# A change to a kernel

A Trainium2 kernel in raw Bass. Each change is traced through the code before it is run; then its result is given, and at the end why.

## The inputs

From the reference program:

~~~python
kernel_name = 'mk_conv_seq_d1_conv_nhwc64_d2a6d4'
_drawn_inputs = setup_inputs
def setup_inputs(seed: int = 0):
    np.random.seed(seed)
    _w = jnp.asarray
    def _rec_inputs():
        import jax
        import jax.numpy as jnp
        _gk = jax.random.key(seed)
        x = -7.109e-05 + 0.9999 * jax.random.normal(jax.random.fold_in(_gk, 1), (64, 128, 128, 64), jnp.float32)
        return x
    x = _rec_inputs()
    def _L0_conv_setup():
        import jax, jax.numpy as jnp
        import numpy as np
        B, H, W, C = (64, 128, 128, 64)
        BN_EPS = 0.001
        key = jax.random.key(seed)
        ks = jax.random.split(key, 12)
        u = lambda k, shape: jax.random.uniform(k, shape, jnp.float32, -0.05, 0.05)
        return {'x': jax.random.normal(ks[0], (B, H, W, C), jnp.float32), 'gamma': jnp.ones((C,), jnp.float32), 'beta': jnp.zeros((C,), jnp.float32), 'moving_mean': jax.random.normal(ks[1], (C,), jnp.float32) * 0.1, 'moving_var': jnp.ones((C,), jnp.float32) + jax.random.uniform(ks[2], (C,), jnp.float32) * 0.1, 'Wq': u(ks[3], (C, C)), 'bq': jnp.zeros((C,), jnp.float32), 'Wk': u(ks[4], (C, C)), 'bk': jnp.zeros((C,), jnp.float32), 'Wv': u(ks[5], (C, C)), 'bv': jnp.zeros((C,), jnp.float32), 'Wo': u(ks[6], (C, C)), 'bo': jnp.zeros((C,), jnp.float32)}
    _L0_conv_all = _L0_conv_setup()
    _L0_conv_in = {k: v for k, v in _L0_conv_all.items() if k in ('gamma', 'beta', 'moving_mean', 'moving_var', 'Wq', 'bq', 'Wk', 'bk', 'Wv', 'bv', 'Wo', 'bo', )}
    del _L0_conv_all
    return {
        "x": x,
        "L0_conv_gamma": _L0_conv_in["gamma"],
        "L0_conv_beta": _L0_conv_in["beta"],
        "L0_conv_moving_mean": _L0_conv_in["moving_mean"],
        "L0_conv_moving_var": _L0_conv_in["moving_var"],
        "L0_conv_Wq": _L0_conv_in["Wq"],
        "L0_conv_bq": _L0_conv_in["bq"],
        "L0_conv_Wk": _L0_conv_in["Wk"],
        "L0_conv_bk": _L0_conv_in["bk"],
        "L0_conv_Wv": _L0_conv_in["Wv"],
        "L0_conv_bv": _L0_conv_in["bv"],
        "L0_conv_Wo": _L0_conv_in["Wo"],
        "L0_conv_bo": _L0_conv_in["bo"],
    }
def setup_inputs(seed=0):
    import zlib
    import numpy as np
    out = dict(_drawn_inputs(seed))
    spreads = {'L0_conv_gamma': (1.0, 0.2),
     'L0_conv_beta': (0.0, 0.1),
     'L0_conv_bq': (0.0, 0.8),
     'L0_conv_bk': (0.0, 0.8),
     'L0_conv_bv': (0.0, 0.348),
     'L0_conv_bo': (0.0, 0.1)}
    factors = {'L0_conv_moving_var': 4.037, 'L0_conv_Wq': 8.0, 'L0_conv_Wk': 8.0, 'L0_conv_Wv': 7.619}
    for name, (base, spread) in spreads.items():
        noise = np.random.default_rng([zlib.crc32(name.encode()), seed]).standard_normal(out[name].shape)
        drawn = base * np.exp(spread * noise) if base else spread * noise
        out[name] = jnp.asarray(drawn.astype(out[name].dtype))
    for name, factor in factors.items():
        out[name] = (out[name] * factor).astype(out[name].dtype)
    return out
~~~

## The kernel

This version passes the check below.

~~~python
from contextlib import ExitStack
import concourse.bass as bass
from concourse import mybir
F32 = mybir.dt.float32
F32R = mybir.dt.float32r
ALU = mybir.AluOpType
ACT = mybir.ActivationFunctionType
AX_X = mybir.AxisListType.X
BN_EPS = 0.001
GROUP = 4
RING = 4
DMA_INC = 16
def build(nc: bass.Bass, x, gamma, beta, mean, var, wq, bq, wk, bk, wv, bv, wo, bo, out):
    B, H, W, C = x.shape
    PAIRS = GROUP // 2
    N = B * H // GROUP
    VW = C + 2
    SCALE = float(C) ** -0.5
    assert W == 128 and 2 * C == 128 and N % RING == 0 and N >= 3 * RING
    x_groups = x.rearrange("b h w c -> (b h) w c").rearrange("(g s) w c -> g w s c", s=GROUP)
    out_groups = out.rearrange("b h w c -> (b h) w c").rearrange("(g s) w c -> g w s c", s=GROUP)
    with ExitStack() as ctx:
        def sb(name, shape, dtype=F32):
            return ctx.enter_context(nc.sbuf_tensor(name, shape, dtype))
        def psum(name):
            return ctx.enter_context(nc.psum_tensor(name, [128, 512], F32))
        def sem(name):
            return ctx.enter_context(nc.semaphore(name))
        def sem_ring(name):
            return [sem(f"{name}{i}") for i in range(RING)]
        x_in = sb("x_in", [128, RING, GROUP, C])
        xT = sb("xT", [128, 2, PAIRS, W])
        xT_high = sb("xT_high", [128, 2, PAIRS, W], F32R)
        xT_low = sb("xT_low", [128, 2, PAIRS, W], F32R)
        gT = sb("gT", [128, PAIRS, W])
        v_aug = sb("v_aug", [128, RING, GROUP, VW])
        probs = sb("probs", [128, GROUP, W])
        probsT = sb("probsT", [128, 2, GROUP, W])
        row_max = sb("row_max", [128, RING, GROUP])
        top = sb("top", [128, RING, GROUP])
        neg_top = sb("neg_top", [128, RING, GROUP])
        inv_sum = sb("inv_sum", [128, RING, GROUP])
        attn = sb("attn", [128, RING, GROUP, C])
        resid = sb("resid", [128, RING, GROUP, C])
        y = sb("y", [128, RING, GROUP, C])
        ident = sb("ident", [128, 128])
        w_g = sb("w_g", [128, 2, C])
        w_g_high = sb("w_g_high", [128, 2, C], F32R)
        w_g_low = sb("w_g_low", [128, 2, C], F32R)
        w_v = sb("w_v", [128, 2, C + 1])
        g_bias = sb("g_bias", [128, 1])
        t_bias = sb("t_bias", [128, 1])
        a_row = sb("a_row", [128, C])
        r_row = sb("r_row", [128, C])
        w_raw = sb("w_raw", [C, 4, C])
        w_fold = sb("w_fold", [C, 3, C])
        w_foldT = sb("w_foldT", [C, 3, 2, C])
        norm_col = sb("norm_col", [C, 4])
        norm_row = sb("norm_row", [128, 5, C])
        bias_col = sb("bias_col", [C, 3])
        bias_fold = sb("bias_fold", [C, 3])
        bias_wide = sb("bias_wide", [C, 2, 128])
        ab_col = sb("ab_col", [C, 2])
        b_row = sb("b_row", [128, C])
        col_tmp = sb("col_tmp", [C, 3])
        row_tmp = sb("row_tmp", [128, 3, C])
        turns_ps, g_ps, v_ps, probsT_ps = (psum(n) for n in ("turns_ps", "g_ps", "v_ps", "probsT_ps"))
        xT_ps = attn_ps = turns_ps
        score_ps = [ctx.enter_context(nc.psum_tensor(f"score_ps{i}", [128, 2, 512], F32)) for i in range(2)]
        x_loaded = sem_ring("x_loaded")
        y_stored = sem_ring("y_stored")
        xT_made = sem_ring("xT_made")
        g_made = sem_ring("g_made")
        v_made = sem_ring("v_made")
        scores_made = sem_ring("scores_made")
        probsT_made = sem_ring("probsT_made")
        attn_made = sem_ring("attn_made")
        xT_kept = sem_ring("xT_kept")
        xT_rounded = sem_ring("xT_rounded")
        xT_split = sem_ring("xT_split")
        max_found = sem_ring("max_found")
        top_found = sem_ring("top_found")
        neg_top_found = sem_ring("neg_top_found")
        sum_inverted = sem_ring("sum_inverted")
        attn_kept = sem_ring("attn_kept")
        g_kept = sem_ring("g_kept")
        v_kept = sem_ring("v_kept")
        probs_found = sem_ring("probs_found")
        probsT_kept = sem_ring("probsT_kept")
        x_scaled = sem_ring("x_scaled")
        resid_found = sem_ring("resid_found")
        y_found = sem_ring("y_found")
        params_loaded = sem("params_loaded")
        pool_const = sem("pool_const")
        dve_setup = sem("dve_setup")
        pe_setup = sem("pe_setup")
        act_setup = sem("act_setup")
        COL_VAR, ROW_VAR, FOLDED, TRANSPOSED, BIASED, WIDE, DVE_READY = 1, 2, 23, 24, 25, 26, 37
        PARAM_DMAS = 4 + 4 + 5 + 3
        class Turn:
            def __init__(self, eng, r, dma):
                self.r = r
                self.uses = {k: eng.snap(r + k) if k else r for k in range(-1, 3)}
                self.dma = {k: eng.snap((r + k) * DMA_INC) for k in range(-1, 3)} if dma else {}
        def uses(r, n):
            k = n // RING + 1
            return r + k if isinstance(r, int) else r.uses[k]
        def dma_uses(r, n):
            k = n // RING + 1
            return DMA_INC * (r + k) if isinstance(r, int) else r.dma[k]
        def group(r, n):
            return (r if isinstance(r, int) else r.r) * RING + n
        def parts(n):
            return n % RING
        block = ctx.enter_context(nc.Block())
        def pipeline(eng, step, dma=False):
            for t in range(-2, 2 * RING):
                step(0, t, True)
            with eng.Fori(2, N // RING - 1) as r:
                turn = Turn(eng, r, dma)
                for t in range(RING):
                    step(turn, t, False)
            for t in range(RING + 2):
                step(N // RING - 1, t, True)
        def exists(r, n, peeled):
            return not peeled or 0 <= group(r, n) < N
        @block.sync
        def _(sp):
            for i, w in enumerate((wq, wk, wv, wo)):
                sp.dma_start(w_raw[:, i, :], w).then_inc(params_loaded, DMA_INC)
            for i, v in enumerate((gamma, beta, mean, var)):
                sp.dma_start(norm_col[:, i:i + 1], v.rearrange("(c o) -> c o", o=1)).then_inc(params_loaded, DMA_INC)
            for i, v in enumerate((gamma, beta, mean, var, bo)):
                sp.dma_start(norm_row[:, i, :], v.rearrange("(o c) -> o c", o=1).broadcast_to([128, C])).then_inc(params_loaded, DMA_INC)
            for i, v in enumerate((bq, bk, bv)):
                sp.dma_start(bias_col[:, i:i + 1], v.rearrange("(c o) -> c o", o=1)).then_inc(params_loaded, DMA_INC)
            def load(r, n, peeled):
                if not exists(r, n, peeled):
                    return
                if not (peeled and group(r, n) < RING):
                    sp.wait_ge(xT_made[parts(n)], uses(r, n - RING))
                    sp.wait_ge(resid_found[parts(n)], uses(r, n - RING))
                sp.dma_start(x_in[:, parts(n), :, :], x_groups[group(r, n)]).then_inc(x_loaded[parts(n)], DMA_INC)
            def store(r, n, peeled):
                if not exists(r, n, peeled):
                    return
                sp.wait_ge(y_found[parts(n)], uses(r, n))
                sp.dma_start(out_groups[group(r, n)], y[:, parts(n), :, :]).then_inc(y_stored[parts(n)], DMA_INC)
            for n in range(RING):
                load(0, n, True)
            def step(r, t, peeled):
                store(r, t - 2, peeled)
                load(r, t + RING + 2, peeled)
            for t in range(-2, 2 * RING):
                step(0, t, True)
            with sp.Fori(2, N // RING - 2) as r:
                turn = Turn(sp, r, False)
                for t in range(RING):
                    step(turn, t, False)
            for t in range(RING):
                step(N // RING - 2, t, True)
            for t in range(RING + 2):
                step(N // RING - 1, t, True)
            for s in y_stored:
                sp.wait_ge(s, DMA_INC * (N // RING))
        @block.gpsimd
        def _(pool):
            nc.gpsimd.memset(ident[:], 0.0).then_inc(pool_const, 1)
            nc.gpsimd.memset(w_g[:], 0.0).then_inc(pool_const, 1)
            nc.gpsimd.memset(w_v[:], 0.0).then_inc(pool_const, 1)
            nc.gpsimd.memset(v_aug[:], 1.0).then_inc(pool_const, 1)
            pool.wait_ge(pool_const, 4)
            nc.gpsimd.affine_select(out=ident[:], in_=ident[:], compare_op=ALU.not_equal, fill=1.0, base=0,
                                    pattern=[[-1, 128]], channel_multiplier=1).then_inc(pool_const, 1)
            a_b = a_row[:, None, :].broadcast_to([128, GROUP, C])
            r_b = r_row[:, None, :].broadcast_to([128, GROUP, C])
            pool.wait_ge(dve_setup, DVE_READY)
            def step(r, t, peeled):
                n = t + 2
                if exists(r, n, peeled):
                    s = parts(n)
                    pool.wait_ge(xT_rounded[s], uses(r, n))
                    nc.gpsimd.tensor_tensor(xT_low[:, n % 2], xT[:, n % 2], xT_high[:, n % 2],
                                            ALU.subtract).then_inc(xT_split[s], 1)
                n = t - 2
                if exists(r, n, peeled):
                    s = parts(n)
                    pool.wait_ge(resid_found[s], uses(r, n))
                    pool.wait_ge(attn_kept[s], uses(r, n))
                    if not (peeled and group(r, n) < RING):
                        pool.wait_ge(y_stored[s], dma_uses(r, n - RING))
                    nc.gpsimd.tensor_tensor(y[:, s], attn[:, s], resid[:, s], ALU.add).then_inc(y_found[s], 1)
                n = t + 2
                if exists(r, n, peeled):
                    s = parts(n)
                    pool.wait_ge(x_loaded[s], dma_uses(r, n))
                    if not (peeled and group(r, n) < RING):
                        pool.wait_ge(y_found[s], uses(r, n - RING))
                    nc.gpsimd.tensor_tensor(resid[:, s], x_in[:, s], a_b, ALU.mult).then_inc(x_scaled[s], 1)
                    pool.wait_ge(x_scaled[s], uses(r, n))
                    nc.gpsimd.tensor_tensor(resid[:, s], resid[:, s], r_b, ALU.add).then_inc(resid_found[s], 1)
            pipeline(pool, step, dma=True)
        @block.scalar
        def _(act):
            act.wait_ge(dve_setup, ROW_VAR)
            nc.scalar.activation(col_tmp[:, 1:2], col_tmp[:, 0:1], ACT.Sqrt).then_inc(act_setup, 1)
            nc.scalar.activation(row_tmp[:, 1, :], row_tmp[:, 0, :], ACT.Sqrt).then_inc(act_setup, 1)
            def step(r, t, peeled):
                n = t - 1
                if exists(r, n, peeled):
                    s = parts(n)
                    act.wait_ge(probsT_made[s], uses(r, n))
                    nc.scalar.activation(probsT[:, n % 2], probsT_ps[:].rearrange("p (s w) -> p s w", s=GROUP), ACT.Copy).then_inc(probsT_kept[s], 1)
                n = t + 1
                if exists(r, n, peeled):
                    s = parts(n)
                    act.wait_ge(g_made[s], uses(r, n))
                    nc.scalar.activation(gT[:], g_ps[:, 0:PAIRS * W], ACT.Identity,
                                         bias=g_bias[:, 0:1]).then_inc(g_kept[s], 1)
                    act.wait_ge(v_made[s], uses(r, n))
                    nc.scalar.activation(v_aug[:, s, :, 0:C + 1],
                                         v_ps[:, 0:GROUP * (C + 1)].rearrange("p (s c) -> p s c", s=GROUP),
                                         ACT.Copy).then_inc(v_kept[s], 1)
                n = t
                if exists(r, n, peeled):
                    s = parts(n)
                    act.wait_ge(neg_top_found[s], uses(r, n))
                    for q in range(GROUP):
                        last = nc.scalar.activation(probs[:, q, :], score_ps[n % 2][:, q % 2, q // 2 * W:(q // 2 + 1) * W], ACT.Exp,
                                                    bias=neg_top[:, s, q:q + 1])
                    last.then_inc(probs_found[s], 1)
            act.wait_ge(dve_setup, DVE_READY)
            pipeline(act, step)
        @block.vector
        def _(dve):
            done = [0]
            def chain(ins):
                done[0] += 1
                ins.then_inc(dve_setup, 1)
                dve.wait_ge(dve_setup, done[0])
            dve.wait_ge(params_loaded, DMA_INC * PARAM_DMAS)
            chain(nc.vector.tensor_scalar(col_tmp[:, 0:1], norm_col[:, 3:4], BN_EPS, None, ALU.add))
            chain(nc.vector.tensor_scalar(row_tmp[:, 0, :], norm_row[:, 3, :], BN_EPS, None, ALU.add))
            assert done[0] == ROW_VAR
            dve.wait_ge(act_setup, 2)
            def refine(root, v, tmp):
                chain(nc.vector.tensor_tensor(tmp, root, root, ALU.mult))
                chain(nc.vector.tensor_tensor(tmp, tmp, v, ALU.mult))
                chain(nc.vector.tensor_scalar(tmp, tmp, -0.5, 1.5, ALU.mult, ALU.add))
                chain(nc.vector.tensor_tensor(root, root, tmp, ALU.mult))
            chain(nc.vector.reciprocal(col_tmp[:, 2:3], col_tmp[:, 1:2]))
            refine(col_tmp[:, 2:3], col_tmp[:, 0:1], col_tmp[:, 1:2])
            chain(nc.vector.tensor_tensor(ab_col[:, 0:1], col_tmp[:, 2:3], norm_col[:, 0:1], ALU.mult))
            chain(nc.vector.tensor_tensor(ab_col[:, 1:2], ab_col[:, 0:1], norm_col[:, 2:3], ALU.mult))
            chain(nc.vector.tensor_tensor(ab_col[:, 1:2], norm_col[:, 1:2], ab_col[:, 1:2], ALU.subtract))
            chain(nc.vector.reciprocal(row_tmp[:, 2, :], row_tmp[:, 1, :]))
            refine(row_tmp[:, 2, :], row_tmp[:, 0, :], row_tmp[:, 1, :])
            chain(nc.vector.tensor_tensor(a_row[:], row_tmp[:, 2, :], norm_row[:, 0, :], ALU.mult))
            chain(nc.vector.tensor_tensor(b_row[:], a_row[:], norm_row[:, 2, :], ALU.mult))
            chain(nc.vector.tensor_tensor(b_row[:], norm_row[:, 1, :], b_row[:], ALU.subtract))
            chain(nc.vector.tensor_tensor(b_row[:], b_row[:], norm_row[:, 4, :], ALU.add))
            chain(nc.vector.tensor_scalar(w_fold[:, 0, :], w_raw[:, 0, :], ab_col[:, 0:1], SCALE, ALU.mult, ALU.mult))
            chain(nc.vector.tensor_scalar(w_fold[:, 1, :], w_raw[:, 1, :], ab_col[:, 0:1], None, ALU.mult))
            chain(nc.vector.tensor_scalar(w_fold[:, 2, :], w_raw[:, 2, :], ab_col[:, 0:1], None, ALU.mult))
            dve.wait_ge(pe_setup, 1)
            chain(nc.vector.tensor_tensor(bias_fold[:], xT_ps[0:C, 0:3], bias_col[:], ALU.add))
            assert done[0] == FOLDED
            dve.wait_ge(pe_setup, 2)
            chain(nc.vector.tensor_copy(w_foldT[:], g_ps[0:C, 0:3 * 2 * C].rearrange("p (k h c) -> p k h c", k=3, h=2)))
            assert done[0] == TRANSPOSED
            chain(nc.vector.tensor_scalar(bias_fold[:, 0:1], bias_fold[:, 0:1], SCALE, None, ALU.mult))
            assert done[0] == BIASED
            chain(nc.vector.tensor_copy(bias_wide[:], bias_fold[:, 0:3:2, None].broadcast_to([C, 2, 128])))
            assert done[0] == WIDE
            dve.wait_ge(pe_setup, 3)
            dve.wait_ge(pool_const, 5)
            for h in range(2):
                p = slice(h * C, (h + 1) * C)
                chain(nc.vector.tensor_copy(w_g[p, h, :], v_ps[p, 0:C]))
                chain(nc.vector.tensor_copy(w_v[p, h, 1:C + 1], v_ps[p, C:2 * C]))
                chain(nc.vector.tensor_copy(w_v[p, h, 0:1], v_ps[p, 2 * C + 1:2 * C + 2]))
            chain(nc.vector.tensor_copy(w_g_high[:], w_g[:]))
            chain(nc.vector.tensor_tensor(w_g_low[:], w_g[:], w_g_high[:], ALU.subtract))
            chain(nc.vector.tensor_copy(g_bias[:], v_ps[:, 2 * C:2 * C + 1]))
            chain(nc.vector.tensor_copy(t_bias[:], v_ps[:, 2 * C + 2:2 * C + 3]))
            chain(nc.vector.tensor_tensor(r_row[:], v_ps[:, 3 * C:4 * C], b_row[:], ALU.add))
            assert done[0] == DVE_READY, done[0]
            def step(r, t, peeled):
                n = t
                if exists(r, n, peeled):
                    s = parts(n)
                    dve.wait_ge(scores_made[s], uses(r, n))
                    nc.vector.tensor_reduce(row_max[:, s, :], score_ps[n % 2][:, :, 0:PAIRS * W].rearrange("p h (k w) -> p k h w", k=PAIRS),
                                            AX_X, ALU.max).then_inc(max_found[s], 1)
                n = t + 2
                if exists(r, n, peeled):
                    s = parts(n)
                    dve.wait_ge(xT_made[s], uses(r, n))
                    nc.vector.tensor_copy(xT[:, n % 2], xT_ps[:, 0:PAIRS * W].rearrange("p (k w) -> p k w", k=PAIRS)) \
                        .then_inc(xT_kept[s], 1)
                n = t
                if exists(r, n, peeled):
                    s = parts(n)
                    dve.wait_ge(max_found[s], uses(r, n))
                    dve.wait_ge(v_kept[s], uses(r, n))
                    nc.vector.scalar_tensor_tensor(out=top[:, s, :], in0=v_aug[:, s, :, 0], scalar=t_bias[:, 0:1],
                                                   in1=row_max[:, s, :], op0=ALU.add, op1=ALU.add).then_inc(top_found[s], 1)
                    dve.wait_ge(top_found[s], uses(r, n))
                    nc.vector.scalar_tensor_tensor(out=neg_top[:, s, :], in0=v_aug[:, s, :, 0], scalar=t_bias[:, 0:1],
                                                   in1=top[:, s, :], op0=ALU.add, op1=ALU.subtract).then_inc(neg_top_found[s], 1)
                n = t + 2
                if exists(r, n, peeled):
                    s = parts(n)
                    dve.wait_ge(xT_kept[s], uses(r, n))
                    nc.vector.tensor_copy(xT_high[:, n % 2], xT[:, n % 2]).then_inc(xT_rounded[s], 1)
                n = t - 2
                if exists(r, n, peeled):
                    s = parts(n)
                    dve.wait_ge(attn_made[s], uses(r, n))
                    rows = attn_ps[:, 0:GROUP * (C + 1)].rearrange("p (s c) -> p s c", s=GROUP)
                    nc.vector.reciprocal(inv_sum[:, s, :], rows[:, :, C]).then_inc(sum_inverted[s], 1)
                    dve.wait_ge(sum_inverted[s], uses(r, n))
                    if not (peeled and group(r, n) < RING):
                        dve.wait_ge(y_found[s], uses(r, n - RING))
                    nc.vector.tensor_tensor(attn[:, s], rows[:, :, 0:C],
                                            inv_sum[:, s, :, None].broadcast_to([128, GROUP, C]),
                                            ALU.mult).then_inc(attn_kept[s], 1)
            pipeline(dve, step)
        @block.tensor
        def _(pe):
            pe.wait_ge(dve_setup, FOLDED - 1)
            for i in range(3):
                last = nc.tensor.matmul(xT_ps[0:C, i:i + 1], w_raw[:, i, :], ab_col[:, 1:2], start=True, stop=True)
            last.then_inc(pe_setup, 1)
            pe.wait_ge(pool_const, 5)
            for i in range(3):
                for h in range(2):
                    last = nc.tensor.transpose(g_ps[0:C, (2 * i + h) * C:(2 * i + h + 1) * C], w_fold[:, i, :],
                                               ident[0:C, 0:C])
            last.then_inc(pe_setup, 1)
            pe.wait_ge(dve_setup, WIDE)
            wqT, wkT, wvT = (w_foldT[:, i].rearrange("p h c -> p (h c)") for i in range(3))
            for o, lhsT, rhs in ((0, wqT, w_foldT[:, 1, 0, :]),
                                 (C, wvT, w_raw[:, 3, :]),
                                 (2 * C, wkT, bias_fold[:, 0:1]),
                                 (2 * C + 1, wqT, bias_fold[:, 1:2]),
                                 (2 * C + 2, bias_wide[:, 0, :], bias_fold[:, 1:2]),
                                 (3 * C, bias_wide[:, 1, :], w_raw[:, 3, :])):
                last = nc.tensor.matmul(v_ps[:, o:o + rhs.shape[1]], lhsT, rhs, start=True, stop=True)
            last.then_inc(pe_setup, 1)
            pe.wait_ge(dve_setup, DVE_READY)
            w_g_high_all = w_g_high[:].rearrange("p h c -> p (h c)")
            w_g_low_all = w_g_low[:].rearrange("p h c -> p (h c)")
            w_v_all = w_v[:].rearrange("p h c -> p (h c)")
            def step(r, t, peeled):
                n = t
                if exists(r, n, peeled):
                    s = parts(n)
                    pe.wait_ge(g_kept[s], uses(r, n))
                    for q in (0, 1, 2, 3):
                        k, h = q // 2, q % 2
                        p = slice(h * C, (h + 1) * C)
                        last = nc.tensor.matmul(score_ps[n % 2][:, h, k * W:(k + 1) * W], gT[p, k, :], xT[p, n % 2, k, :],
                                                start=True, stop=True)
                    last.then_inc(scores_made[s], 1)
                n = t - 1
                if exists(r, n, peeled):
                    s = parts(n)
                    pe.wait_ge(probs_found[s], uses(r, n))
                    if not (peeled and group(r, n) < 1):
                        pe.wait_ge(probsT_kept[parts(n - 1)], uses(r, n - 1))
                    for q in range(GROUP):
                        last = nc.tensor.transpose(probsT_ps[:, q * W:(q + 1) * W], probs[:, q, :], ident[:])
                    last.then_inc(probsT_made[s], 1)
                n = t + 2
                if exists(r, n, peeled):
                    s = parts(n)
                    pe.wait_ge(x_loaded[s], dma_uses(r, n))
                    if not (peeled and group(r, n) < RING + 1):
                        pe.wait_ge(attn_kept[parts(n - 5)], uses(r, n - 5))
                    elif group(r, n) > 0:
                        pe.wait_ge(xT_kept[parts(n - 1)], uses(r, n - 1))
                    for k in range(PAIRS):
                        last = nc.tensor.transpose(xT_ps[:, k * W:(k + 1) * W],
                                                   x_in[:, s, 2 * k:2 * k + 2, :].rearrange("p s c -> p (s c)"), ident[:])
                    last.then_inc(xT_made[s], 1)
                n = t + 1
                if exists(r, n, peeled):
                    s = parts(n)
                    pe.wait_ge(xT_kept[s], uses(r, n))
                    pe.wait_ge(xT_split[s], uses(r, n))
                    g_parts = ((w_g_low_all, xT_high), (w_g_high_all, xT_low), (w_g_high_all, xT_high))
                    for i, (w_part, x_part) in enumerate(g_parts):
                        last = nc.tensor.matmul(g_ps[:, 0:PAIRS * W], w_part, x_part[:, n % 2].rearrange("p k w -> p (k w)"),
                                                start=(i == 0), stop=(i == len(g_parts) - 1))
                    last.then_inc(g_made[s], 1)
                    if not (peeled and group(r, n) < 1):
                        pe.wait_ge(v_kept[parts(n - 1)], uses(r, n - 1))
                    for k in range(PAIRS):
                        last = nc.tensor.matmul(v_ps[:, k * 2 * (C + 1):(k + 1) * 2 * (C + 1)], xT[:, n % 2, k, :], w_v_all,
                                                start=True, stop=True)
                    last.then_inc(v_made[s], 1)
                n = t - 2
                if exists(r, n, peeled):
                    s = parts(n)
                    pe.wait_ge(probsT_kept[s], uses(r, n))
                    if not (peeled and group(r, n) + 4 >= N):
                        pe.wait_ge(xT_kept[s], uses(r, n + 4))
                    else:
                        pe.wait_ge(attn_kept[parts(n - 1)], uses(r, n - 1))
                    for q in range(GROUP):
                        last = nc.tensor.matmul(attn_ps[:, q * (C + 1):(q + 1) * (C + 1)], probsT[:, n % 2, q, :],
                                                v_aug[:, s, q, 1:VW], start=True, stop=True)
                    last.then_inc(attn_made[s], 1)
            pipeline(pe, step, dma=True)
_PARAMS = ["gamma", "beta", "moving_mean", "moving_var", "Wq", "bq", "Wk", "bk", "Wv", "bv", "Wo", "bo"]
def kernel(**inputs):
    import numpy as np
    import concourse.bacc as bacc
    from concourse.bass_utils import run_bass_kernel_spmd
    nc = bacc.Bacc("TRN2", target_bir_lowering=False, num_devices=1)
    arrays, aps = {}, []
    for name in ["x"] + ["L0_conv_" + p for p in _PARAMS]:
        a = np.ascontiguousarray(inputs[name])
        arrays[f"in_{name}"] = a
        aps.append(nc.dram_tensor(f"in_{name}", a.shape, mybir.dt.from_np(a.dtype), kind="ExternalInput").ap())
    aps.append(nc.dram_tensor("out_0", inputs["x"].shape, F32, kind="ExternalOutput").ap())
    build(nc, *aps)
    r = run_bass_kernel_spmd(nc, [arrays], core_ids=[0])
    return r.results[0]["out_0"]
~~~

## The check

Each version is built for the chip and then run in the instruction-level simulator with its race detector on. The run must end, and the outputs must be finite and agree with the reference within bounds. A version can fail by a data race, a semaphore race, a deadlock, NaN or inf, wrong values, a read of memory that it has not written, or a refusal by the build. The simulator fills memory that was never written with NaN and refuses most reads of bytes that still belong to an earlier tile. The race detector takes semaphore waits and drains, with what follows from them, as order. Queue order serves between TensorE's matmuls and transposes, except in the row-tile case below; on another engine it does not order a compute instruction's write after an earlier compute instruction's read, whatever the distance. It also counts as data races, when nothing orders them, two engines on one PSUM bank and 32-partition quadrant, reads included; two matmuls from different row tiles of one tiling mode into one bank and quadrant; and two Pool instructions in which different Q7 cores both read or both write the same 16 partitions, the cores being counted from each operand's start partition. A wait on an engine's compute instruction covers its earlier compute instructions. Most reads of SBUF or PSUM bytes last written under another tensor's name are refused, padding included.

## Change 1, to the kernel above

~~~diff
--- before.py
+++ after.py
@@ -32,7 +32,9 @@
         xT = sb("xT", [128, 2, PAIRS, W])
         xT_high = sb("xT_high", [128, 2, PAIRS, W], F32R)
         xT_low = sb("xT_low", [128, 2, PAIRS, W], F32R)
-        gT = sb("gT", [128, PAIRS, W])
+        x_diag = sb("x_diag", [128, 2, 2, PAIRS, 2, W], F32R)
+        g_high = sb("g_high", [128, PAIRS, W], F32R)
+        g_low = sb("g_low", [128, PAIRS, W], F32R)
         v_aug = sb("v_aug", [128, RING, GROUP, VW])
         probs = sb("probs", [128, GROUP, W])
         probsT = sb("probsT", [128, 2, GROUP, W])
@@ -40,8 +42,8 @@
         top = sb("top", [128, RING, GROUP])
         neg_top = sb("neg_top", [128, RING, GROUP])
         inv_sum = sb("inv_sum", [128, RING, GROUP])
-        attn = sb("attn", [128, RING, GROUP, C])
-        resid = sb("resid", [128, RING, GROUP, C])
+        x_scaled_rows = sb("x_scaled_rows", [128, RING, GROUP, C])
+        attn = sb("attn", [128, GROUP, C])
         y = sb("y", [128, RING, GROUP, C])
         ident = sb("ident", [128, 128])
         w_g = sb("w_g", [128, 2, C])
@@ -49,9 +51,9 @@
         w_g_low = sb("w_g_low", [128, 2, C], F32R)
         w_v = sb("w_v", [128, 2, C + 1])
         g_bias = sb("g_bias", [128, 1])
-        t_bias = sb("t_bias", [128, 1])
+        v_bias = sb("v_bias", [128, C + 1])
         a_row = sb("a_row", [128, C])
-        r_row = sb("r_row", [128, C])
+        pair_mask = sb("pair_mask", [128, 2])
         w_raw = sb("w_raw", [C, 4, C])
         w_fold = sb("w_fold", [C, 3, C])
         w_foldT = sb("w_foldT", [C, 3, 2, C])
@@ -64,9 +66,8 @@
         b_row = sb("b_row", [128, C])
         col_tmp = sb("col_tmp", [C, 3])
         row_tmp = sb("row_tmp", [128, 3, C])
-        turns_ps, g_ps, v_ps, probsT_ps = (psum(n) for n in ("turns_ps", "g_ps", "v_ps", "probsT_ps"))
-        xT_ps = attn_ps = turns_ps
-        score_ps = [ctx.enter_context(nc.psum_tensor(f"score_ps{i}", [128, 2, 512], F32)) for i in range(2)]
+        xT_ps, g_ps, v_ps, probsT_ps, attn_ps = (psum(n) for n in ("xT_ps", "g_ps", "v_ps", "probsT_ps", "attn_ps"))
+        score_ps = [psum(f"score_ps{i}") for i in range(2)]
         x_loaded = sem_ring("x_loaded")
         y_stored = sem_ring("y_stored")
         xT_made = sem_ring("xT_made")
@@ -78,17 +79,20 @@
         xT_kept = sem_ring("xT_kept")
         xT_rounded = sem_ring("xT_rounded")
         xT_split = sem_ring("xT_split")
+        diag0_high = sem_ring("diag0_high")
+        diag1_high = sem_ring("diag1_high")
+        diag_low = sem_ring("diag_low")
         max_found = sem_ring("max_found")
         top_found = sem_ring("top_found")
         neg_top_found = sem_ring("neg_top_found")
         sum_inverted = sem_ring("sum_inverted")
         attn_kept = sem_ring("attn_kept")
-        g_kept = sem_ring("g_kept")
+        g_rounded = sem_ring("g_rounded")
+        g_split = sem_ring("g_split")
         v_kept = sem_ring("v_kept")
         probs_found = sem_ring("probs_found")
         probsT_kept = sem_ring("probsT_kept")
         x_scaled = sem_ring("x_scaled")
-        resid_found = sem_ring("resid_found")
         y_found = sem_ring("y_found")
         params_loaded = sem("params_loaded")
         pool_const = sem("pool_const")
@@ -114,13 +118,13 @@
             return n % RING
         block = ctx.enter_context(nc.Block())
         def pipeline(eng, step, dma=False):
-            for t in range(-2, 2 * RING):
+            for t in range(-3, 2 * RING):
                 step(0, t, True)
             with eng.Fori(2, N // RING - 1) as r:
                 turn = Turn(eng, r, dma)
                 for t in range(RING):
                     step(turn, t, False)
-            for t in range(RING + 2):
+            for t in range(RING + 3):
                 step(N // RING - 1, t, True)
         def exists(r, n, peeled):
             return not peeled or 0 <= group(r, n) < N
@@ -137,21 +141,21 @@
             def load(r, n, peeled):
                 if not exists(r, n, peeled):
                     return
-                if not (peeled and group(r, n) < RING):
+                if exists(r, n - RING, peeled):
                     sp.wait_ge(xT_made[parts(n)], uses(r, n - RING))
-                    sp.wait_ge(resid_found[parts(n)], uses(r, n - RING))
+                    sp.wait_ge(x_scaled[parts(n)], uses(r, n - RING))
                 sp.dma_start(x_in[:, parts(n), :, :], x_groups[group(r, n)]).then_inc(x_loaded[parts(n)], DMA_INC)
             def store(r, n, peeled):
                 if not exists(r, n, peeled):
                     return
                 sp.wait_ge(y_found[parts(n)], uses(r, n))
                 sp.dma_start(out_groups[group(r, n)], y[:, parts(n), :, :]).then_inc(y_stored[parts(n)], DMA_INC)
-            for n in range(RING):
+            for n in range(2):
                 load(0, n, True)
             def step(r, t, peeled):
-                store(r, t - 2, peeled)
-                load(r, t + RING + 2, peeled)
-            for t in range(-2, 2 * RING):
+                store(r, t - 3, peeled)
+                load(r, t + RING + 1, peeled)
+            for t in range(-3, 2 * RING):
                 step(0, t, True)
             with sp.Fori(2, N // RING - 2) as r:
                 turn = Turn(sp, r, False)
@@ -159,7 +163,7 @@
                     step(turn, t, False)
             for t in range(RING):
                 step(N // RING - 2, t, True)
-            for t in range(RING + 2):
+            for t in range(RING + 3):
                 step(N // RING - 1, t, True)
             for s in y_stored:
                 sp.wait_ge(s, DMA_INC * (N // RING))
@@ -169,36 +173,36 @@
             nc.gpsimd.memset(w_g[:], 0.0).then_inc(pool_const, 1)
             nc.gpsimd.memset(w_v[:], 0.0).then_inc(pool_const, 1)
             nc.gpsimd.memset(v_aug[:], 1.0).then_inc(pool_const, 1)
-            pool.wait_ge(pool_const, 4)
+            nc.gpsimd.memset(x_diag[:].bitcast(F32), 0.0).then_inc(pool_const, 1)
+            nc.gpsimd.memset(pair_mask[:], 0.0).then_inc(pool_const, 1)
+            pool.wait_ge(pool_const, 6)
             nc.gpsimd.affine_select(out=ident[:], in_=ident[:], compare_op=ALU.not_equal, fill=1.0, base=0,
                                     pattern=[[-1, 128]], channel_multiplier=1).then_inc(pool_const, 1)
+            for h in range(2):
+                pool.wait_ge(pool_const, 7 + h)
+                nc.gpsimd.memset(pair_mask[h * C:(h + 1) * C, h:h + 1], 1.0).then_inc(pool_const, 1)
             a_b = a_row[:, None, :].broadcast_to([128, GROUP, C])
-            r_b = r_row[:, None, :].broadcast_to([128, GROUP, C])
+            mask_b = pair_mask[:, None, :, None].broadcast_to([128, PAIRS, 2, W])
             pool.wait_ge(dve_setup, DVE_READY)
             def step(r, t, peeled):
+                n = t + 1
+                if exists(r, n, peeled):
+                    s = parts(n)
+                    pool.wait_ge(xT_split[s], uses(r, n))
+                    if exists(r, n - 2, peeled):
+                        pool.wait_ge(scores_made[parts(n - 2)], uses(r, n - 2))
+                    nc.gpsimd.tensor_tensor(x_diag[:, n % 2, 1], xT_low[:, n % 2, :, None, :].broadcast_to([128, PAIRS, 2, W]),
+                                            mask_b, ALU.mult).then_inc(diag_low[s], 1)
+                    pool.wait_ge(x_loaded[s], dma_uses(r, n))
+                    if exists(r, n - RING, peeled):
+                        pool.wait_ge(y_found[s], uses(r, n - RING))
+                    nc.gpsimd.tensor_tensor(x_scaled_rows[:, s], x_in[:, s], a_b, ALU.mult).then_inc(x_scaled[s], 1)
                 n = t + 2
                 if exists(r, n, peeled):
                     s = parts(n)
                     pool.wait_ge(xT_rounded[s], uses(r, n))
                     nc.gpsimd.tensor_tensor(xT_low[:, n % 2], xT[:, n % 2], xT_high[:, n % 2],
                                             ALU.subtract).then_inc(xT_split[s], 1)
-                n = t - 2
-                if exists(r, n, peeled):
-                    s = parts(n)
-                    pool.wait_ge(resid_found[s], uses(r, n))
-                    pool.wait_ge(attn_kept[s], uses(r, n))
-                    if not (peeled and group(r, n) < RING):
-                        pool.wait_ge(y_stored[s], dma_uses(r, n - RING))
-                    nc.gpsimd.tensor_tensor(y[:, s], attn[:, s], resid[:, s], ALU.add).then_inc(y_found[s], 1)
-                n = t + 2
-                if exists(r, n, peeled):
-                    s = parts(n)
-                    pool.wait_ge(x_loaded[s], dma_uses(r, n))
-                    if not (peeled and group(r, n) < RING):
-                        pool.wait_ge(y_found[s], uses(r, n - RING))
-                    nc.gpsimd.tensor_tensor(resid[:, s], x_in[:, s], a_b, ALU.mult).then_inc(x_scaled[s], 1)
-                    pool.wait_ge(x_scaled[s], uses(r, n))
-                    nc.gpsimd.tensor_tensor(resid[:, s], resid[:, s], r_b, ALU.add).then_inc(resid_found[s], 1)
             pipeline(pool, step, dma=True)
         @block.scalar
         def _(act):
@@ -206,6 +210,22 @@
             nc.scalar.activation(col_tmp[:, 1:2], col_tmp[:, 0:1], ACT.Sqrt).then_inc(act_setup, 1)
             nc.scalar.activation(row_tmp[:, 1, :], row_tmp[:, 0, :], ACT.Sqrt).then_inc(act_setup, 1)
             def step(r, t, peeled):
+                n = t + 2
+                if exists(r, n, peeled):
+                    s = parts(n)
+                    act.wait_ge(xT_made[s], uses(r, n))
+                    if exists(r, n - 2, peeled):
+                        act.wait_ge(v_made[parts(n - 2)], uses(r, n - 2))
+                        act.wait_ge(diag_low[parts(n - 2)], uses(r, n - 2))
+                    nc.scalar.activation(xT[:, n % 2], xT_ps[:, 0:PAIRS * W].rearrange("p (k w) -> p k w", k=PAIRS),
+                                         ACT.Copy).then_inc(xT_kept[s], 1)
+                n = t + 1
+                if exists(r, n, peeled):
+                    s = parts(n)
+                    act.wait_ge(xT_rounded[s], uses(r, n))
+                    if exists(r, n - 2, peeled):
+                        act.wait_ge(scores_made[parts(n - 2)], uses(r, n - 2))
+                    nc.scalar.activation(x_diag[0:C, n % 2, 0, :, 0, :], xT_high[0:C, n % 2], ACT.Copy).then_inc(diag0_high[s], 1)
                 n = t - 1
                 if exists(r, n, peeled):
                     s = parts(n)
@@ -215,18 +235,14 @@
                 if exists(r, n, peeled):
                     s = parts(n)
                     act.wait_ge(g_made[s], uses(r, n))
-                    nc.scalar.activation(gT[:], g_ps[:, 0:PAIRS * W], ACT.Identity,
-                                         bias=g_bias[:, 0:1]).then_inc(g_kept[s], 1)
-                    act.wait_ge(v_made[s], uses(r, n))
-                    nc.scalar.activation(v_aug[:, s, :, 0:C + 1],
-                                         v_ps[:, 0:GROUP * (C + 1)].rearrange("p (s c) -> p s c", s=GROUP),
-                                         ACT.Copy).then_inc(v_kept[s], 1)
+                    nc.scalar.activation(g_high[:].rearrange("p k w -> p (k w)"), g_ps[:, 0:PAIRS * W], ACT.Identity,
+                                         bias=g_bias[:, 0:1]).then_inc(g_rounded[s], 1)
                 n = t
                 if exists(r, n, peeled):
                     s = parts(n)
                     act.wait_ge(neg_top_found[s], uses(r, n))
                     for q in range(GROUP):
-                        last = nc.scalar.activation(probs[:, q, :], score_ps[n % 2][:, q % 2, q // 2 * W:(q // 2 + 1) * W], ACT.Exp,
+                        last = nc.scalar.activation(probs[:, q, :], score_ps[n % 2][:, q * W:(q + 1) * W], ACT.Exp,
                                                     bias=neg_top[:, s, q:q + 1])
                     last.then_inc(probs_found[s], 1)
             act.wait_ge(dve_setup, DVE_READY)
@@ -263,7 +279,7 @@
             chain(nc.vector.tensor_scalar(w_fold[:, 1, :], w_raw[:, 1, :], ab_col[:, 0:1], None, ALU.mult))
             chain(nc.vector.tensor_scalar(w_fold[:, 2, :], w_raw[:, 2, :], ab_col[:, 0:1], None, ALU.mult))
             dve.wait_ge(pe_setup, 1)
-            chain(nc.vector.tensor_tensor(bias_fold[:], xT_ps[0:C, 0:3], bias_col[:], ALU.add))
+            chain(nc.vector.tensor_tensor(bias_fold[:], attn_ps[0:C, 0:3], bias_col[:], ALU.add))
             assert done[0] == FOLDED
             dve.wait_ge(pe_setup, 2)
             chain(nc.vector.tensor_copy(w_foldT[:], g_ps[0:C, 0:3 * 2 * C].rearrange("p (k h c) -> p k h c", k=3, h=2)))
@@ -273,7 +289,7 @@
             chain(nc.vector.tensor_copy(bias_wide[:], bias_fold[:, 0:3:2, None].broadcast_to([C, 2, 128])))
             assert done[0] == WIDE
             dve.wait_ge(pe_setup, 3)
-            dve.wait_ge(pool_const, 5)
+            dve.wait_ge(pool_const, 9)
             for h in range(2):
                 p = slice(h * C, (h + 1) * C)
                 chain(nc.vector.tensor_copy(w_g[p, h, :], v_ps[p, 0:C]))
@@ -282,57 +298,82 @@
             chain(nc.vector.tensor_copy(w_g_high[:], w_g[:]))
             chain(nc.vector.tensor_tensor(w_g_low[:], w_g[:], w_g_high[:], ALU.subtract))
             chain(nc.vector.tensor_copy(g_bias[:], v_ps[:, 2 * C:2 * C + 1]))
-            chain(nc.vector.tensor_copy(t_bias[:], v_ps[:, 2 * C + 2:2 * C + 3]))
-            chain(nc.vector.tensor_tensor(r_row[:], v_ps[:, 3 * C:4 * C], b_row[:], ALU.add))
+            chain(nc.vector.tensor_copy(v_bias[:, 0:1], v_ps[:, 2 * C + 2:2 * C + 3]))
+            chain(nc.vector.tensor_tensor(v_bias[:, 1:C + 1], v_ps[:, 3 * C:4 * C], b_row[:], ALU.add))
             assert done[0] == DVE_READY, done[0]
+            v_bias_b = v_bias[:, None, :].broadcast_to([128, GROUP, C + 1])
             def step(r, t, peeled):
+                n = t - 3
+                if exists(r, n, peeled):
+                    s = parts(n)
+                    dve.wait_ge(attn_made[s], uses(r, n))
+                    nc.vector.reciprocal(inv_sum[:, s, :], attn_ps[:, 0:GROUP * (C + 1)].rearrange("p (s c) -> p s c", s=GROUP)[:, :, C]) \
+                        .then_inc(sum_inverted[s], 1)
+                n = t
+                if exists(r, n, peeled):
+                    s = parts(n)
+                    dve.wait_ge(v_made[s], uses(r, n))
+                    nc.vector.tensor_tensor(v_aug[:, s, :, 0:C + 1], v_ps[:, 0:GROUP * (C + 1)].rearrange("p (s c) -> p s c", s=GROUP),
+                                            v_bias_b, ALU.add).then_inc(v_kept[s], 1)
+                n = t - 3
+                if exists(r, n, peeled):
+                    s = parts(n)
+                    dve.wait_ge(sum_inverted[s], uses(r, n))
+                    nc.vector.tensor_tensor(attn[:], attn_ps[:, 0:GROUP * (C + 1)].rearrange("p (s c) -> p s c", s=GROUP)[:, :, 0:C],
+                                            inv_sum[:, s, :, None].broadcast_to([128, GROUP, C]),
+                                            ALU.mult).then_inc(attn_kept[s], 1)
                 n = t
                 if exists(r, n, peeled):
                     s = parts(n)
                     dve.wait_ge(scores_made[s], uses(r, n))
-                    nc.vector.tensor_reduce(row_max[:, s, :], score_ps[n % 2][:, :, 0:PAIRS * W].rearrange("p h (k w) -> p k h w", k=PAIRS),
+                    nc.vector.tensor_reduce(row_max[:, s, :], score_ps[n % 2][:].rearrange("p (s w) -> p s w", s=GROUP),
                                             AX_X, ALU.max).then_inc(max_found[s], 1)
-                n = t + 2
-                if exists(r, n, peeled):
-                    s = parts(n)
-                    dve.wait_ge(xT_made[s], uses(r, n))
-                    nc.vector.tensor_copy(xT[:, n % 2], xT_ps[:, 0:PAIRS * W].rearrange("p (k w) -> p k w", k=PAIRS)) \
-                        .then_inc(xT_kept[s], 1)
+                n = t + 1
+                if exists(r, n, peeled):
+                    s = parts(n)
+                    dve.wait_ge(xT_rounded[s], uses(r, n))
+                    if exists(r, n - 2, peeled):
+                        dve.wait_ge(scores_made[parts(n - 2)], uses(r, n - 2))
+                    nc.vector.tensor_copy(x_diag[C:2 * C, n % 2, 0, :, 1, :], xT_high[C:2 * C, n % 2]).then_inc(diag1_high[s], 1)
                 n = t
                 if exists(r, n, peeled):
                     s = parts(n)
                     dve.wait_ge(max_found[s], uses(r, n))
                     dve.wait_ge(v_kept[s], uses(r, n))
-                    nc.vector.scalar_tensor_tensor(out=top[:, s, :], in0=v_aug[:, s, :, 0], scalar=t_bias[:, 0:1],
-                                                   in1=row_max[:, s, :], op0=ALU.add, op1=ALU.add).then_inc(top_found[s], 1)
-                    dve.wait_ge(top_found[s], uses(r, n))
-                    nc.vector.scalar_tensor_tensor(out=neg_top[:, s, :], in0=v_aug[:, s, :, 0], scalar=t_bias[:, 0:1],
-                                                   in1=top[:, s, :], op0=ALU.add, op1=ALU.subtract).then_inc(neg_top_found[s], 1)
+                    nc.vector.tensor_tensor(top[:, s, :], v_aug[:, s, :, 0], row_max[:, s, :], ALU.add).then_inc(top_found[s], 1)
                 n = t + 2
                 if exists(r, n, peeled):
                     s = parts(n)
                     dve.wait_ge(xT_kept[s], uses(r, n))
                     nc.vector.tensor_copy(xT_high[:, n % 2], xT[:, n % 2]).then_inc(xT_rounded[s], 1)
-                n = t - 2
-                if exists(r, n, peeled):
-                    s = parts(n)
-                    dve.wait_ge(attn_made[s], uses(r, n))
-                    rows = attn_ps[:, 0:GROUP * (C + 1)].rearrange("p (s c) -> p s c", s=GROUP)
-                    nc.vector.reciprocal(inv_sum[:, s, :], rows[:, :, C]).then_inc(sum_inverted[s], 1)
-                    dve.wait_ge(sum_inverted[s], uses(r, n))
-                    if not (peeled and group(r, n) < RING):
-                        dve.wait_ge(y_found[s], uses(r, n - RING))
-                    nc.vector.tensor_tensor(attn[:, s], rows[:, :, 0:C],
-                                            inv_sum[:, s, :, None].broadcast_to([128, GROUP, C]),
-                                            ALU.mult).then_inc(attn_kept[s], 1)
-            pipeline(dve, step)
+                n = t
+                if exists(r, n, peeled):
+                    s = parts(n)
+                    dve.wait_ge(top_found[s], uses(r, n))
+                    nc.vector.tensor_tensor(neg_top[:, s, :], v_aug[:, s, :, 0], top[:, s, :], ALU.subtract).then_inc(neg_top_found[s], 1)
+                n = t - 3
+                if exists(r, n, peeled):
+                    s = parts(n)
+                    dve.wait_ge(attn_kept[s], uses(r, n))
+                    dve.wait_ge(x_scaled[s], uses(r, n))
+                    if exists(r, n - RING, peeled):
+                        dve.wait_ge(y_stored[s], dma_uses(r, n - RING))
+                    nc.vector.tensor_tensor(y[:, s], attn[:], x_scaled_rows[:, s], ALU.add).then_inc(y_found[s], 1)
+                n = t + 1
+                if exists(r, n, peeled):
+                    s = parts(n)
+                    dve.wait_ge(g_rounded[s], uses(r, n))
+                    nc.vector.scalar_tensor_tensor(out=g_low[:].rearrange("p k w -> p (k w)"), in0=g_ps[:, 0:PAIRS * W],
+                                                   scalar=g_bias[:, 0:1], in1=g_high[:].rearrange("p k w -> p (k w)"),
+                                                   op0=ALU.add, op1=ALU.subtract).then_inc(g_split[s], 1)
+            pipeline(dve, step, dma=True)
         @block.tensor
         def _(pe):
             pe.wait_ge(dve_setup, FOLDED - 1)
             for i in range(3):
-                last = nc.tensor.matmul(xT_ps[0:C, i:i + 1], w_raw[:, i, :], ab_col[:, 1:2], start=True, stop=True)
+                last = nc.tensor.matmul(attn_ps[0:C, i:i + 1], w_raw[:, i, :], ab_col[:, 1:2], start=True, stop=True)
             last.then_inc(pe_setup, 1)
-            pe.wait_ge(pool_const, 5)
+            pe.wait_ge(pool_const, 7)
             for i in range(3):
                 for h in range(2):
                     last = nc.tensor.transpose(g_ps[0:C, (2 * i + h) * C:(2 * i + h + 1) * C], w_fold[:, i, :],
@@ -356,29 +397,31 @@
                 n = t
                 if exists(r, n, peeled):
                     s = parts(n)
-                    pe.wait_ge(g_kept[s], uses(r, n))
-                    for q in (0, 1, 2, 3):
-                        k, h = q // 2, q % 2
-                        p = slice(h * C, (h + 1) * C)
-                        last = nc.tensor.matmul(score_ps[n % 2][:, h, k * W:(k + 1) * W], gT[p, k, :], xT[p, n % 2, k, :],
-                                                start=True, stop=True)
+                    pe.wait_ge(g_split[s], uses(r, n))
+                    pe.wait_ge(diag0_high[s], uses(r, n))
+                    pe.wait_ge(diag1_high[s], uses(r, n))
+                    pe.wait_ge(diag_low[s], uses(r, n))
+                    score_parts = ((g_low, 0), (g_high, 1), (g_high, 0))
+                    for k in range(PAIRS):
+                        for i, (g_part, x_part) in enumerate(score_parts):
+                            last = nc.tensor.matmul(score_ps[n % 2][:, k * 2 * W:(k + 1) * 2 * W], g_part[:, k, :],
+                                                    x_diag[:, n % 2, x_part, k].rearrange("p h w -> p (h w)"),
+                                                    start=(i == 0), stop=(i == len(score_parts) - 1))
                     last.then_inc(scores_made[s], 1)
                 n = t - 1
                 if exists(r, n, peeled):
                     s = parts(n)
                     pe.wait_ge(probs_found[s], uses(r, n))
-                    if not (peeled and group(r, n) < 1):
+                    if exists(r, n - 1, peeled):
                         pe.wait_ge(probsT_kept[parts(n - 1)], uses(r, n - 1))
                     for q in range(GROUP):
                         last = nc.tensor.transpose(probsT_ps[:, q * W:(q + 1) * W], probs[:, q, :], ident[:])
                     last.then_inc(probsT_made[s], 1)
-                n = t + 2
+                n = t + 3
                 if exists(r, n, peeled):
                     s = parts(n)
                     pe.wait_ge(x_loaded[s], dma_uses(r, n))
-                    if not (peeled and group(r, n) < RING + 1):
-                        pe.wait_ge(attn_kept[parts(n - 5)], uses(r, n - 5))
-                    elif group(r, n) > 0:
+                    if exists(r, n - 1, peeled):
                         pe.wait_ge(xT_kept[parts(n - 1)], uses(r, n - 1))
                     for k in range(PAIRS):
                         last = nc.tensor.transpose(xT_ps[:, k * W:(k + 1) * W],
@@ -387,14 +430,14 @@
                 n = t + 1
                 if exists(r, n, peeled):
                     s = parts(n)
-                    pe.wait_ge(xT_kept[s], uses(r, n))
                     pe.wait_ge(xT_split[s], uses(r, n))
                     g_parts = ((w_g_low_all, xT_high), (w_g_high_all, xT_low), (w_g_high_all, xT_high))
                     for i, (w_part, x_part) in enumerate(g_parts):
                         last = nc.tensor.matmul(g_ps[:, 0:PAIRS * W], w_part, x_part[:, n % 2].rearrange("p k w -> p (k w)"),
                                                 start=(i == 0), stop=(i == len(g_parts) - 1))
                     last.then_inc(g_made[s], 1)
-                    if not (peeled and group(r, n) < 1):
+                    pe.wait_ge(xT_kept[s], uses(r, n))
+                    if exists(r, n - 1, peeled):
                         pe.wait_ge(v_kept[parts(n - 1)], uses(r, n - 1))
                     for k in range(PAIRS):
                         last = nc.tensor.matmul(v_ps[:, k * 2 * (C + 1):(k + 1) * 2 * (C + 1)], xT[:, n % 2, k, :], w_v_all,
@@ -404,9 +447,7 @@
                 if exists(r, n, peeled):
                     s = parts(n)
                     pe.wait_ge(probsT_kept[s], uses(r, n))
-                    if not (peeled and group(r, n) + 4 >= N):
-                        pe.wait_ge(xT_kept[s], uses(r, n + 4))
-                    else:
+                    if exists(r, n - 1, peeled):
                         pe.wait_ge(attn_kept[parts(n - 1)], uses(r, n - 1))
                     for q in range(GROUP):
                         last = nc.tensor.matmul(attn_ps[:, q * (C + 1):(q + 1) * (C + 1)], probsT[:, n % 2, q, :],
~~~

### Trace

1. Diff, in order.
   - `gT` gives way to `g_high`/`g_low` (F32R). `x_diag` [128,2,2,2,2,128] F32R is new.
   - `attn` becomes one slot, `resid` becomes `x_scaled_rows`, `t_bias`/`r_row` become `v_bias`, and `pair_mask` is new.
   - PSUM: `xT_ps` and `attn_ps` separate, and each `score_ps` shrinks to one bank.
   - Semaphore rings: `diag0_high`, `diag1_high`, `diag_low`, `g_rounded`, `g_split` arrive. `g_kept` and `resid_found` go.
   - The pipeline runs from t=-3 to RING+3, and SP preloads 2 groups.
   - Pool: two more memsets, mask memsets, `diag_low`, scaling. Its final add is removed.
   - ACT: copies xT, writes half of the high diagonal, rounds g. Its v copy is removed.
   - DVE: v plus bias, the other diagonal half, `y`, `g_low`.
   - PE: scores are three F32R products per pair, and xT moves to t+3.

2. Space. PSUM holds 5 + 2 = 7 banks of 8. `x_diag` takes 16·128·4 = 8192 bytes per partition. The ring buffers are about 4 KiB each, so SBUF is nowhere near 208 KiB.

3. Coverage, with N = 2048 and 512 turns. Peeled r=0 runs t=-3..7, the loop runs r=2..510, and r=511 runs t=0..6. For n=t-3 the last group is 2044+3 = 2047. SP preloads 0 and 1, then step t=-3 loads 2 and t=7 loads 12. Loop r=2, t=0 loads 13, and r=509, t=3 loads 2044. Peeled r=510 loads 2045..2047. No gap.

4. `Turn` keys are -1..2. DVE's `dma_uses(r, n - RING)` with n=t-3 reaches -7, and -7//4+1 = -1, which is present. PE's n=t+3 reaches 6, key 2. SP's load reaches n=8 but only asks for `uses(r, n - RING)`, key 2. DVE now passes `dma=True`, as its `y_stored` wait needs.

5. `pool_const`. Six memsets, then `wait_ge(pool_const, 6)`, so 7 can only be `affine_select`. Mask memset h=0 waits for 7 and h=1 waits for 8, ending at 9. PE's wait for 7 has one meaning. The memset starting at partition 64 uses other Q7 cores than a full-width one, but the wait before it and `dve_setup` at 37 (after DVE's wait for 9) separate it from its neighbours.

6. Is every byte of `x_diag` written before PE reads it? The memset zeros all of it. ACT and DVE wait directly or indirectly on 9. ACT writes partitions 0:64 at h=0, DVE writes 64:128 at h=1, and Pool writes the whole low part. PE waits for all three. The memset goes through `.bitcast(F32)` under the same name, and zero is unchanged by rounding. Whether the builder demands a rounding producer for an F32R operand is not in the printed lines, and the Trainium skill does not say.

7. Overwriting `x_diag` slot n%2: all three writers wait for `scores_made` of n-2. For n=0,1 only the memset precedes.

8. xT slots. ACT writes xT(t+2) after `v_made`(t) and `diag_low`(t). The first covers PE's read. The second covers Pool's subtraction, and through `xT_rounded` DVE's read. xT_high(t+2) waits for `xT_kept`(t+2), which covers ACT's earlier diagonal read, Pool's reads and PE's g product. DVE's own read for `diag1_high`(t) is a write-after-read on one engine: is it ordered? PE waits for `diag1_high` before scores(t), and DVE waits for `scores_made`(t) before the overwrite. Ordered. xT_low(t+2) follows through `xT_rounded`(t+2) and its chain to `diag_low`(t) and `v_made`(t).

9. g. ACT reads `g_ps` after `g_made`, and DVE reads it after `g_rounded`, so the bank is never shared. PE writes g(t+1) after having waited for `g_split`(t) at the scores. ACT's write of `g_high`(t+1) follows `g_made`(t+1), which lies behind scores(t) on PE. `g_low` inherits that.

10. The single `attn`. y(t-4) reads it at the end of DVE step t-1, and the product for t-3 overwrites it in step t. Queue order alone would not serve. `dve.wait_ge(sum_inverted[s], ...)` stands before the write, and its reciprocal was issued after y(t-4). A wait on it covers the earlier read.

11. Other reuse.
    - `v_aug`(n) is written after `attn_made`(n-3), behind PE's attn(n-4); DVE's neg_top(n-4) read precedes that through ACT's exp.
    - `inv_sum`(n) is written after `attn_made`(n), which required `attn_kept`(n-1).
    - `x_scaled_rows` waits for `y_found`(n-4), and `y` waits for `y_stored`(n-4).
    - `x_in` waits for `xT_made` and `x_scaled`, its only two readers.
    - `probs` is overwritten after `probsT_made`(t-1).

12. Banks. xT_ps: PE waits for `xT_kept`(n-1). v_ps: `v_kept`(n-1), DVE the only reader. attn_ps: `attn_kept`(n-1), covering the reciprocal too. score_ps[n%2]: PE waited for `probs_found`(n-2) in step n-1, and that implies DVE's reduction. probsT_ps keeps its wait. Setup now uses attn_ps in both PE and DVE.

13. Cycles at step t. PE scores(t) needs items of step t-1. PE xT(t+3) needs ACT's first item of step t, which needs PE, Pool and their items of t-1. DVE v(t) comes before its scores wait. ACT g(t+1) needs PE's g, which needs `xT_split`(t+1) from Pool t-1. ACT exp(t) needs neg_top(t), which DVE issues before its `g_rounded` wait. Pool's `y_found`(t-3) comes from DVE step t, which needs nothing from Pool step t. SP load(t+3) at step t-2 needs Pool t-2 and DVE t-2. No cycle. At start, load 4 at t=-1 waits for `x_scaled`(0), which needs only load 0.

14. Arithmetic. Stationary `g[:, k, :]` against a block-diagonal operand gives column h·128+w' from partitions of half h only, landing at q=2k+h, as ACT and DVE read it. low·high + high·low + high·high drops only low·low. Bias column 0 joins `v_aug`, so top and neg_top keep their expressions. The row bias added to v is multiplied by a softmax that sums to 1 after division. The ones column C+1 is untouched. Chain count stays 37.

15. Operand rules. The mask product has three free dimensions, which the `s3s3d3_tt` form holds. Every DVE two-input op has at most one PSUM input, and SBUF pairs start at partition 0. Pool touches no PSUM. F32R score width is 256 columns in half a bank, with k=1 starting at column 256.

16. Weighing: no fault follows from the lines. The riskiest new access is the one-slot `attn`, closed by the `sum_inverted` wait. The remaining doubt is the F32 memset feeding an F32R operand. The forecast is that the version passes.

Verdict before the run: it passes the check (chance of passing: 80 in 100).

### Result

The version passed the check.

## Why change 1 passed

A near version failed with a data race:

~~~text
RaceCondition: Serialization hazard (Pool instruction with Q7 core 4 reading SBUF partitions 64-79 then Pool instruction with Q7 core 0 reading SBUF partitions 64-79): the earlier instruction is Pool instruction #12 and engine Pool is only synchronized with Pool instructions through #11 when the current instruction issues; two Q7 cores both reading, or both writing, the same 16 SBUF partitions at the same time can corrupt data and hang the Pool engine (seen on trn2 hardware). Make the Pool engine wait for the earlier instruction's completion before it issues the current one.
Earlier instruction:
[cut]
~~~

From that version to this one (the hunks that bear on the fault; 2 others are left out):

~~~diff
--- before.py
+++ after.py
@@ -54,4 +54,5 @@
         v_bias = sb("v_bias", [128, C + 1])
         a_row = sb("a_row", [128, C])
+        pair_mask = sb("pair_mask", [128, 2])
         w_raw = sb("w_raw", [C, 4, C])
         w_fold = sb("w_fold", [C, 3, C])
@@ -174,8 +175,13 @@
             nc.gpsimd.memset(v_aug[:], 1.0).then_inc(pool_const, 1)
             nc.gpsimd.memset(x_diag[:].bitcast(F32), 0.0).then_inc(pool_const, 1)
-            pool.wait_ge(pool_const, 5)
+            nc.gpsimd.memset(pair_mask[:], 0.0).then_inc(pool_const, 1)
+            pool.wait_ge(pool_const, 6)
             nc.gpsimd.affine_select(out=ident[:], in_=ident[:], compare_op=ALU.not_equal, fill=1.0, base=0,
                                     pattern=[[-1, 128]], channel_multiplier=1).then_inc(pool_const, 1)
+            for h in range(2):
+                pool.wait_ge(pool_const, 7 + h)
+                nc.gpsimd.memset(pair_mask[h * C:(h + 1) * C, h:h + 1], 1.0).then_inc(pool_const, 1)
             a_b = a_row[:, None, :].broadcast_to([128, GROUP, C])
+            mask_b = pair_mask[:, None, :, None].broadcast_to([128, PAIRS, 2, W])
             pool.wait_ge(dve_setup, DVE_READY)
             def step(r, t, peeled):
@@ -183,11 +189,9 @@
                 if exists(r, n, peeled):
                     s = parts(n)
-                    pool.wait_ge(xT_rounded[s], uses(r, n))
+                    pool.wait_ge(xT_split[s], uses(r, n))
                     if exists(r, n - 2, peeled):
                         pool.wait_ge(scores_made[parts(n - 2)], uses(r, n - 2))
-                    for h in range(2):
-                        p = slice(h * C, (h + 1) * C)
-                        last = nc.gpsimd.tensor_tensor(x_diag[p, n % 2, 1, :, h, :], xT[p, n % 2], xT_high[p, n % 2], ALU.subtract)
-                    last.then_inc(diag_low[s], 1)
+                    nc.gpsimd.tensor_tensor(x_diag[:, n % 2, 1], xT_low[:, n % 2, :, None, :].broadcast_to([128, PAIRS, 2, W]),
+                                            mask_b, ALU.mult).then_inc(diag_low[s], 1)
                     pool.wait_ge(x_loaded[s], dma_uses(r, n))
                     if exists(r, n - RING, peeled):
~~~

The passing version could break most easily in Pool's low diagonal. Its output needs a different half of the partitions for each `h`, which invites an operand starting at partition 64. The deciding rule comes from the message: two Q7 cores must not both read the same 16 partitions without a wait. The check adds that the cores are counted from the operand's start partition.

The near version ran `tensor_tensor(x_diag[p, ...], xT[p, n % 2], xT_high[p, n % 2], ...)` for two slices. For h=1 the operands start at 64, so core 0 reads 64-79, while a full-width Pool instruction reads them with core 4. Its `xT_rounded` wait is on DVE and does not cover the preceding Pool instruction. The pair is likely the previous step's `xT_low` subtraction and the h=1 slice; the message is cut before naming them.

Here one product, `xT_low[...] * mask_b`, starts at partition 0, like every other Pool operand in the loop. Each core therefore keeps its own 16 partitions. `pair_mask` supplies the zeros. The half-width accesses left are two setup memsets: `pool.wait_ge(pool_const, 7 + h)` orders each after its predecessor, and `dve_setup` at 37 follows DVE's wait for 9. The new `xT_split` wait orders the product after the subtraction it reads.

On a chip. No chip run of this version is shown, and a pass in the simulator leaves that open.

The trace in hindsight. The forecast was right. Step 5 came closest to the real risk: it applied the Q7 core rule to the mask memset at partition 64 and closed it with the `pool_const` waits. It was not carried into the loop, where the near version failed; step 15 checks start partitions only for DVE, and step 16 ranks the one-slot `attn` as riskiest instead. Steps 8 to 13 close the reuse and cycle risks with real lines. Step 6 left open whether an F32 memset may fill an F32R operand; the build and run accepted it, which settles that for the checker only.

To carry over. When a Pool instruction in a loop is split or moved onto a partition slice, count its Q7 cores from the slice's start and compare them with the neighbouring full-width Pool instructions; a wait on another engine's earlier work does not separate them unless it follows from the neighbour's completion.
